# A change to a kernel

A Trainium2 kernel in Tile for eight cores. Each change is traced through the code before it is run; then its result is given, and at the end why.

## The inputs

From the reference program:

~~~python
kernel_name = 'mk_adaln_d1_jaxref_r4_c55e5d'
_drawn_inputs = setup_float32
def setup_float32(seed: int=0):
    np.random.seed(seed)
    _w = jnp.asarray
    def _L0_attn_setup():
        import jax, jax.numpy as jnp
        import numpy as np
        B, T = (4, 512)
        D_MODEL = 256
        N_HEADS = 8
        HEAD_DIM = 64
        KV_LRANK = 64
        def _orthogonalize_per_head(w):
            chunks = w.reshape(N_HEADS, HEAD_DIM, D_MODEL)
            def ns(m):
                A = m @ m.T
                Bm = 1.5 * jnp.eye(HEAD_DIM, dtype=m.dtype) - 0.5 * A
                return Bm @ m
            return jax.vmap(ns)(chunks).reshape(w.shape)
        key = jax.random.key(0)
        ks = jax.random.split(key, 6)
        def lin(k, out_dim, in_dim):
            bound = 1.0 / np.sqrt(in_dim)
            return jax.random.uniform(k, (out_dim, in_dim), jnp.float32, -bound, bound)
        Wq = _orthogonalize_per_head(lin(ks[0], N_HEADS * HEAD_DIM, D_MODEL))
        return {'x': jax.random.normal(ks[1], (B, T, D_MODEL), jnp.float32), 'Wq': Wq, 'Wkv_down': lin(ks[2], KV_LRANK, D_MODEL), 'Wk_up': lin(ks[3], N_HEADS * HEAD_DIM, KV_LRANK), 'Wv_up': lin(ks[4], N_HEADS * HEAD_DIM, KV_LRANK), 'Wo': lin(ks[5], D_MODEL, N_HEADS * HEAD_DIM)}
    _L0_attn_in = _L0_attn_setup()
    def _L0_ffn_setup():
        import jax, jax.numpy as jnp
        import numpy as np
        R = 64
        key = jax.random.key(0)
        k1, k2, k3 = jax.random.split(key, 3)
        B, S, D_IN, D_OUT = (8, 1024, 256, 256)
        x = jax.random.normal(k1, (B, S, D_IN), dtype=jnp.float32)
        weight = jax.random.normal(k2, (D_OUT, D_IN), dtype=jnp.float32) * (1.0 / np.sqrt(D_IN))
        disha = jax.random.normal(k3, (R, D_OUT), dtype=jnp.float32) * 0.01
        return {'x': x, 'weight': weight, 'disha': disha}
    _L0_ffn_in = _L0_ffn_setup()
    _L0_c = _w((lambda *s: np.random.randn(*s).astype(np.float32) * 0.05)(16, 256))
    _L0_wmod = _w((lambda *s: np.random.randn(*s).astype(np.float32) * 0.05)(256, 6 * 256) * 256 ** (-0.5))
    _d = {'L0_attn_x': _L0_attn_in['x'], 'L0_attn_Wq': _L0_attn_in['Wq'], 'L0_attn_Wkv_down': _L0_attn_in['Wkv_down'], 'L0_attn_Wk_up': _L0_attn_in['Wk_up'], 'L0_attn_Wv_up': _L0_attn_in['Wv_up'], 'L0_attn_Wo': _L0_attn_in['Wo'], 'L0_ffn_weight': _L0_ffn_in['weight'], 'L0_ffn_disha': _L0_ffn_in['disha'], 'L0_c': _L0_c, 'L0_wmod': _L0_wmod}
    _x0 = _d['L0_attn_x']
    _d['L0_attn_x'] = jax.random.normal(jax.random.fold_in(jax.random.key(0), 1), (16, 1024, 256), dtype=_x0.dtype)
    del _x0
    return _d
def setup_float32(seed=0):
    import zlib
    import numpy as np
    out = dict(_drawn_inputs(seed))
    spreads = {}
    factors = {'L0_attn_Wq': 8.0,
     'L0_attn_Wkv_down': 8.0,
     'L0_attn_Wk_up': 8.0,
     'L0_attn_Wv_up': 8.0,
     'L0_attn_Wo': 8.0,
     'L0_ffn_weight': 5.997,
     'L0_ffn_disha': 37.496}
    for name, (base, spread) in spreads.items():
        noise = np.random.default_rng([zlib.crc32(name.encode()), seed]).standard_normal(out[name].shape)
        drawn = base * np.exp(spread * noise) if base else spread * noise
        out[name] = jnp.asarray(drawn.astype(out[name].dtype))
    for name, factor in factors.items():
        out[name] = (out[name] * factor).astype(out[name].dtype)
    return out
def setup_inputs():
    return {k: jnp.asarray(v).astype(jnp.bfloat16) for k, v in setup_float32(0).items()}
~~~

## The kernel

This version passes the check below.

~~~python
import concourse.tile as tile
from concourse import bass, mybir
from concourse.libnrt import (
    PhysicalAddress,
    get_dma_mask_from_physical,
    logical_to_physical_core_id,
)
from concourse.masks import make_identity
F32 = mybir.dt.float32
F16 = mybir.dt.float16
BF = mybir.dt.bfloat16
ACT = mybir.ActivationFunctionType
ALU = mybir.AluOpType
AX = mybir.AxisListType
ENG = mybir.EngineType
N_B = 2
EPS = 1e-5
def input_shard_spec():
    eight = ("core_a", "core_b", "hbm")
    return {
        "L0_attn_x": (eight, None, None),
        "L0_c": (eight, None),
    }
def kernel(tc, ins, outs):
    nc = tc.nc
    x = ins["L0_attn_x"]
    out = outs[0]
    with (
        tc.sbuf_pool(name="const", bufs=1) as const,
        tc.sbuf_pool(name="work", bufs=2) as work,
        tc.psum_pool(name="mx", bufs=2) as mxp,
        tc.psum_pool(name="sp", bufs=1) as sp,
        tc.psum_pool(name="acc", bufs=2) as accp,
    ):
        _body(tc, nc, ins, x, out, const, work, mxp, sp, accp)
def _body(tc, nc, ins, x, out, const, work, mxp, sp, accp):
    V, S, G, T = nc.vector, nc.scalar, nc.gpsimd, nc.tensor
    def ring():
        return mxp.tile([128, 2, 512], F32, tag="mx", name="mx")
    def acc(shape, dt=F32):
        return accp.tile(shape, dt, tag="acc", name="acc")
    warm = const.tile([128, 512], F16, name="warm")
    V.memset(warm[:], 0.0)
    def keep_warm(n, cols=512):
        t = ring()
        for _ in range(n):
            T.matmul(
                t[:, 0, 0:cols], lhsT=warm[:, 0:128], rhs=warm[:, 0:cols],
                start=True, stop=True,
            )
    xs = [const.tile([128, 4, 256], BF, name=f"x_{f}") for f in range(4)]
    def load_x(f):
        b, qh = divmod(f, 2)
        nc.sync.dma_start(
            xs[f][:],
            x[b, qh * 512 : (qh + 1) * 512, :].rearrange("(p t) d -> p t d", t=4),
        )
    cT = const.tile([128, 2, N_B], BF, name="cT")
    with nc.allow_non_contiguous_dma(reason="512 values of c, transposed"):
        for b in range(N_B):
            nc.scalar.dma_start(
                cT[:, :, b], ins["L0_c"][b, :].rearrange("(k p) -> p k", p=128)
            )
    S.preload_act_table_set("natural_log_exp_and_others")
    load_x(0)
    load_x(1)
    wd = const.tile([64, 256], BF, name="wd")
    nc.sync.dma_start(wd[:], ins["L0_attn_Wkv_down"][:, :])
    wmod = const.tile([128, 2, 1536], BF, name="wmod")
    wmod_v = ins["L0_wmod"].rearrange("(k p) n -> p k n", p=128)
    nc.sync.dma_start(wmod[:, :, 0:512], wmod_v[:, :, 0:512])
    wq = const.tile([128, 4, 256], BF, name="wq")
    nc.sync.dma_start(wq[:], ins["L0_attn_Wq"].rearrange("(k p) n -> p k n", p=128))
    wk = const.tile([128, 4, 64], BF, name="wk")
    nc.sync.dma_start(wk[:], ins["L0_attn_Wk_up"].rearrange("(k p) n -> p k n", p=128))
    load_x(2)
    load_x(3)
    nc.sync.dma_start(wmod[:, :, 512:1536], wmod_v[:, :, 512:1536])
    wo = const.tile([128, 2, 512], BF, name="wo")
    nc.sync.dma_start(wo[:], ins["L0_attn_Wo"].rearrange("(k p) n -> p k n", p=128))
    wv = const.tile([128, 4, 64], BF, name="wv")
    nc.sync.dma_start(wv[:], ins["L0_attn_Wv_up"].rearrange("(k p) n -> p k n", p=128))
    wf = const.tile([128, 2, 256], BF, name="wf")
    nc.sync.dma_start(wf[:], ins["L0_ffn_weight"].rearrange("(k p) n -> p k n", p=128))
    dish = const.tile([128, 256], BF, name="dish")
    for i in range(2):
        nc.sync.dma_start(dish[i * 64 : (i + 1) * 64, :], ins["L0_ffn_disha"][:, :])
    idf = const.tile([128, 128], F32, name="idf")
    make_identity(nc, idf[:])
    id16 = const.tile([128, 128], F16, name="id16")
    G.tensor_copy(id16[:], idf[:])
    idb = const.tile([128, 128], BF, name="idb")
    G.tensor_copy(idb[:], idf[:])
    ones = const.tile([128, 128], F16, name="ones")
    G.memset(ones[:], 0.0)
    G.memset(ones[0:1, :], 16.0)
    G.memset(ones[64:65, :], 16.0)
    N_M = 2
    mrow = []
    m16 = []
    for i in range(N_M):
        t = const.tile([128, 512], F16, name=f"mrow{i}")
        G.memset(t[:], 0.0)
        mrow.append(t)
        t = const.tile([128, 32], F16, name=f"m16_{i}")
        G.memset(t[:], 0.0)
        m16.append(t)
    def stats(src, mv, k):
        st = work.tile([128, 6], F32, tag="bnst", name="bnst", bufs=4)
        V.bn_stats(st[:], src)
        V.bn_aggr(mv[:, k, :], st[:])
    def rstd_of(mv, rs, ks):
        ln = work.tile([128, 8], F32, tag="lnv", name="lnv")
        S.activation(ln[:, ks], mv[:, ks, 1], ACT.Ln, bias=eps_t[:, 0:1])
        S.activation(rs[:, ks], ln[:, ks], ACT.Exp, scale=-0.5)
    eps_t = const.tile([128, 1], F32, name="eps_t")
    V.memset(eps_t[:], EPS)
    xn = [None, None]
    lnst = {}
    def ln1_stats(b, half):
        if half == 0:
            mv = work.tile([128, 8, 2], F32, tag="mv1", name="mv1")
            rs = work.tile([128, 8], F32, tag="rs1", name="rs1")
            nb = work.tile([128, 8], F32, tag="nb1", name="nb1")
            lnst[b] = mv, rs, nb
            xn[b] = work.tile([128, 8, 256], F16, tag="xn", name="xn", bufs=1)
        mv, rs, nb = lnst[b]
        for k in range(half * 4, half * 4 + 4):
            stats(xs[b * 2 + half][:, k % 4, :], mv, k)
        ks = slice(half * 4, half * 4 + 4)
        rstd_of(mv, rs, ks)
        V.scalar_tensor_tensor(
            nb[:, ks], mv[:, ks, 0], -1.0, rs[:, ks], ALU.mult, ALU.mult
        )
    def ln1_norm(b, half, on_act):
        mv, rs, nb = lnst[b]
        for i in range(4):
            k = half * 4 + i
            src = xs[b * 2 + half][:, i, :]
            if i in on_act:
                S.activation(
                    xn[b][:, k, :], src, ACT.Identity,
                    scale=rs[:, k : k + 1], bias=nb[:, k : k + 1],
                )
            else:
                V.tensor_scalar(
                    xn[b][:, k, :], src, mv[:, k, 0:1], rs[:, k : k + 1],
                    ALU.subtract, ALU.mult,
                )
    sil = const.tile([128, 2, N_B], F32, name="sil")
    sil_b = const.tile([128, 3, 2, N_B], BF, name="sil_b")
    modT = const.tile([128, 4, 2, N_B], F32, name="modT")
    gate = const.tile([128, 2, N_B, 256], F32, name="gate")
    def silu_c():
        cf = work.tile([128, 2, N_B], F32, tag="cf", name="cf", bufs=1)
        V.tensor_copy(cf[:], cT[:])
        e = work.tile([128, 2, N_B], F32, tag="ce", name="ce", bufs=1)
        V.tensor_scalar_max(e[:], cf[:], -80.0)
        S.activation(e[:], e[:], ACT.Exp, scale=-1.0)
        V.tensor_scalar_add(e[:], e[:], 1.0)
        V.reciprocal(e[:], e[:])
        V.tensor_mul(sil[:], cf[:], e[:])
        rem = work.tile([128, 2, N_B], F32, tag="crem", name="crem", bufs=1)
        V.tensor_copy(sil_b[:, 0], sil[:])
        V.tensor_sub(rem[:], sil[:], sil_b[:, 0])
        V.tensor_copy(sil_b[:, 1], rem[:])
        V.tensor_sub(rem[:], rem[:], sil_b[:, 1])
        V.tensor_copy(sil_b[:, 2], rem[:])
        G.tensor_copy(rep[:], sil_b[:].unsqueeze(4).to_broadcast([128, 3, 2, N_B, 128]))
    rep = work.tile([128, 3, 2, N_B, 128], BF, tag="x1b", name="silrep", bufs=1)
    def modulation_T(js):
        ps = acc([128, 2, 2, N_B])
        for i, j in enumerate(js):
            blk = (0, 1, 3, 4)[j]
            for c in range(2):
                n = 0
                for k in range(2):
                    for s in range(2):
                        T.matmul(
                            ps[:, i, c, :],
                            lhsT=wmod[:, k, blk * 256 + c * 128 : blk * 256 + (c + 1) * 128],
                            rhs=sil_b[:, s, k, :],
                            start=n == 0, stop=n == 3,
                        )
                        n += 1
        for i, j in enumerate(js):
            V.tensor_scalar_add(modT[:, j], ps[:, i], float(j % 2))
    scratch = []
    def gates(b, j):
        ps = acc([128, 256])
        blk = (2, 5)[j]
        n = 0
        for k in range(2):
            for s in range(3):
                T.matmul(
                    ps[:], lhsT=rep[:, s, k, b, :],
                    rhs=wmod[:, k, blk * 256 : (blk + 1) * 256],
                    start=n == 0, stop=n == 5,
                )
                n += 1
        if not scratch:
            scratch.append(work.tile([128, 4, 256], F32, tag="xn", name="scr", bufs=1))
        g = scratch[0][:, j, :]
        S.copy(g, ps[:])
        pos = work.tile([128, 256], F32, tag="oT", name="gpos")
        neg = work.tile([128, 256], F32, tag="oT", name="gneg")
        G.tensor_scalar_max(pos[:], g, 0.25)
        G.tensor_scalar_min(neg[:], g, -0.25)
        G.tensor_scalar(g, g, 0.0, None, ALU.is_ge)
        G.tensor_sub(pos[:], pos[:], neg[:])
        G.tensor_mul(pos[:], pos[:], g)
        G.tensor_add(gate[:, j, b, :], pos[:], neg[:])
    wdT = const.tile([128, 2, 128], F16, name="wdT")
    A = const.tile([128, 2, 4, 2, 64], F16, name="A")
    Bg = [const.tile([128, 4, 256], F16, name=f"Bg{b}") for b in range(N_B)]
    sbrow = [const.tile([128, 256], F32, name=f"sbrow{b}") for b in range(N_B)]
    avg = const.tile([128, 128], F16, name="avg")
    G.memset(avg[:], 1.0 / 256.0)
    W2g = [const.tile([128, 2, 256], F16, name=f"W2g{b}") for b in range(N_B)]
    def weights_q():
        ps = acc([128, 2, 64], BF)
        for k in range(2):
            T.transpose(ps[:, k, :], wd[:, k * 128 : (k + 1) * 128], idb[0:64, 0:64])
        for i in range(2):
            S.copy(wdT[:, :, i * 64 : (i + 1) * 64], ps[:])
        pa = ring()
        for h in range(2):
            for c in range(2):
                for p in range(4):
                    T.matmul(
                        pa[:, h, c * 256 + p * 64 : c * 256 + (p + 1) * 64],
                        lhsT=wq[h * 64 : (h + 1) * 64, p, c * 128 : (c + 1) * 128],
                        rhs=wk[h * 64 : (h + 1) * 64, p, :],
                        start=True, stop=True,
                    )
        for h in range(2):
            S.mul(
                A[:, :, :, h, :],
                pa[:, h, :].rearrange("d (c p r) -> d c p r", c=2, p=4),
                0.125,
            )
    woT = const.tile([128, 4, 256], BF, name="woT")
    W2 = const.tile([128, 2, 256], F32, name="W2")
    Bw = {}
    def w_oT(half):
        ps = acc([128, 2, 256], BF)
        for j in range(2):
            for o in range(2):
                T.transpose(
                    ps[:, j, o * 128 : (o + 1) * 128],
                    wo[:, o, (half * 2 + j) * 128 : (half * 2 + j + 1) * 128],
                    idb[:],
                )
        S.copy(woT[:, half * 2 : half * 2 + 2, :], ps[:])
    def w_2():
        ps = acc([128, 2, 256], BF)
        for c in range(2):
            for o in range(2):
                T.transpose(
                    ps[:, c, o * 128 : (o + 1) * 128],
                    wf[:, o, c * 128 : (c + 1) * 128], idb[:],
                )
        S.copy(W2[:], ps[:])
        G.tensor_tensor(
            W2[:], W2[:], dish[:].unsqueeze(1).to_broadcast([128, 2, 256]), ALU.add
        )
    def w_B(half):
        if half == 0:
            Bw[0] = const.tile([128, 4, 256], F16, name="Bw")
        pb = acc([128, 2, 256])
        for j in range(2):
            p = half * 2 + j
            for h in range(2):
                hs = slice(h * 64, (h + 1) * 64)
                T.matmul(
                    pb[hs, j, :],
                    lhsT=wv[hs, p, :], rhs=woT[hs, p, :], start=True, stop=True,
                )
        S.copy(Bw[0][:, half * 2 : half * 2 + 2, :], pb[:])
    def w_Bg(b):
        for half in range(2):
            hs = slice(half * 2, half * 2 + 2)
            G.tensor_tensor(
                Bg[b][:, hs], Bw[0][:, hs],
                gate[:, 0, b, :].unsqueeze(1).to_broadcast([128, 2, 256]), ALU.mult,
            )
    wg_ = {}
    def w_f0(b):
        wg = work.tile([128, 2, 256], F32, tag="x1h", name="wg", bufs=1)
        wg_[b] = wg
        G.tensor_tensor(
            wg[:], W2[:],
            gate[:, 1, b, :].unsqueeze(1).to_broadcast([128, 2, 256]), ALU.mult,
        )
        w16 = work.tile([128, 2, 256], F16, tag="w16", name="w16", bufs=1)
        G.tensor_copy(w16[:], wg[:])
        rep2 = work.tile([128, 2, 128], F16, tag="sbrep", name="sbrep", bufs=1)
        G.tensor_copy(rep2[:], modT[:, 2, :, b].unsqueeze(2).to_broadcast([128, 2, 128]))
        for c in range(2):
            G.tensor_scalar(
                wg[:, c, :], wg[:, c, :], modT[:, 3, c, b : b + 1], None, ALU.mult
            )
        w16c = work.tile([128, 2, 256], F16, tag="w16c", name="w16c", bufs=1)
        G.tensor_copy(w16c[:], wg[:])
        wg_[b] = wg, w16, rep2, w16c
    def w_f1(b):
        wg, w16, rep2, w16c = wg_[b]
        ps = acc([128, 2, 256])
        for c in range(2):
            T.matmul(
                ps[:, 0, :], lhsT=rep2[:, c, :], rhs=w16[:, c, :],
                start=c == 0, stop=c == 1,
            )
        for c in range(2):
            T.matmul(
                ps[:, 1, :], lhsT=avg[:], rhs=w16c[:, c, :], start=c == 0, stop=c == 1
            )
        S.copy(sbrow[b][:], ps[:, 0, :])
        cm = scratch[0][:, 2, :]
        S.copy(cm, ps[:, 1, :])
        G.tensor_tensor(
            W2g[b][:], wg[:], cm.unsqueeze(1).to_broadcast([128, 2, 256]), ALU.subtract
        )
    hT, latd, lat16, latn = {}, {}, {}, {}
    def prep_hT(b, half):
        if half == 0:
            hT[b] = work.tile([128, 2, 1024], F16, tag="hT", name="hT")
        ps = acc([128, 2, 512], F16)
        for c in range(2):
            for k in range(4):
                T.transpose(
                    ps[:, c, k * 128 : (k + 1) * 128],
                    xn[b][:, half * 4 + k, c * 128 : (c + 1) * 128], id16[:],
                )
        for c in range(2):
            o = hT[b][:, c, half * 512 : (half + 1) * 512]
            if c == 0:
                V.tensor_scalar(
                    o, ps[:, c], modT[:, 1, c, b : b + 1], modT[:, 0, c, b : b + 1],
                    ALU.mult, ALU.add,
                )
            else:
                S.activation(
                    o, ps[:, c], ACT.Identity,
                    scale=modT[:, 1, c, b : b + 1], bias=modT[:, 0, c, b : b + 1],
                )
    lf = {}
    def prep_lat(b, th):
        if th == 0:
            lat16[b] = work.tile([128, 1024], F16, tag="lat16", name="lat16")
            lf[b] = work.tile([128, 1024], F32, tag="x1", name="lf")
        sl = slice(th * 512, (th + 1) * 512)
        ps = acc([128, 512])
        for c in range(2):
            T.matmul(
                ps[:], lhsT=wdT[:, c, :], rhs=hT[b][:, c, sl], start=c == 0, stop=c == 1
            )
        if b == 0:
            V.tensor_scalar_mul(lat16[b][:, sl], ps[:], 1.0 / 16.0)
        else:
            S.mul(lat16[b][:, sl], ps[:], 1.0 / 16.0)
        S.copy(lf[b][:, sl], ps[:])
    def prep_diff(b):
        d = work.tile([128, 1024], F16, tag="latd", name="latd")
        latd[b] = d
        eff = work.tile([128, 128], F32, tag="eff", name="eff", bufs=1)
        for c in range(8):
            sl = slice(c * 128, (c + 1) * 128)
            if c == 0:
                G.tensor_copy(d[:, sl], lf[b][:, sl])
                G.tensor_copy(eff[:], d[:, sl])
                continue
            G.tensor_sub(d[:, sl], lf[b][:, sl], eff[:])
            if c < 7:
                G.tensor_add(eff[:], eff[:], d[:, sl])
    def prep_latn(b):
        ln = work.tile([128, 8, 65], F16, tag="latn", name="latn")
        latn[b] = ln
        ps = acc([128, 8, 64])
        for k in range(8):
            for c in range(2):
                T.matmul(
                    ps[:, k, :], lhsT=hT[b][:, c, k * 128 : (k + 1) * 128],
                    rhs=wdT[:, c, 0:64], start=c == 0, stop=c == 1,
                )
        G.memset(ln[:, :, 64:65], 1.0)
        S.copy(ln[:, :, 0:64], ps[:])
    units = [(b, qh, p) for b in range(N_B) for qh in range(2) for p in range(4)]
    NU = len(units)
    qT, mp, P, O = {}, {}, {}, {}
    On = {}
    mt = {}
    HS = (slice(0, 64), slice(64, 128))
    def is_half(u):
        return u >= NU - 4
    def half_of(u):
        k = u - (NU - 4)
        return (k % 2) * 2, (k // 2) * 2
    def on_view(u, h):
        b, qh, p = units[u]
        o = On[(b, qh)]
        if is_half(u):
            p0, t0 = half_of(u)
            return o[:, t0 : t0 + 2, p0 * 2 : p0 * 2 + 4, :].rearrange(
                "q t (i h) r -> q h i t r", h=2
            )[:, h]
        return o[:, :, p * 2 + h, :]
    def o_view(u, o):
        if is_half(u):
            return o.rearrange("q (i t) r -> q i t r", i=2)
        return o
    def rc_view(u, r):
        if is_half(u):
            return r.rearrange("q (i t) -> q i t", i=2).unsqueeze(3).to_broadcast(
                [128, 2, 2, 64]
            )
        return r.unsqueeze(2).to_broadcast([128, 4, 64])
    def q_proj(u):
        b, qh, p = units[u]
        ps = acc([128, 512])
        parts = [(p, 0, 512)]
        if is_half(u):
            p0, t0 = half_of(u)
            parts = [(p0, t0 * 128, 256), (p0 + 1, t0 * 128, 256)]
        for i, (pp, q0, n) in enumerate(parts):
            for c in range(2):
                T.matmul(
                    ps[:, i * n : (i + 1) * n],
                    lhsT=A[:, c, pp, :, :].rearrange("d h r -> d (h r)"),
                    rhs=hT[b][:, c, qh * 512 + q0 : qh * 512 + q0 + n],
                    start=c == 0, stop=c == 1,
                )
        q = work.tile([128, 512], F16, tag="qT", name="qT", bufs=8)
        S.copy(q[:], ps[:])
        qT[u] = q
    def max_mm(u, i, h):
        b, qh, p = units[u]
        t, kh = i // 2, i % 2
        if (u, i) not in mt:
            mt[(u, i)] = mxp.tile([128, 2, 512], F32, tag="mx", name="mx")
        T.matmul(
            mt[(u, i)][:, h, :], lhsT=qT[u][HS[h], t * 128 : (t + 1) * 128],
            rhs=lat16[b][HS[h], kh * 512 : (kh + 1) * 512], start=True, stop=True,
        )
    def max_red(u, i):
        t, kh = i // 2, i % 2
        if i == 0:
            mp[u] = work.tile([128, 2, 2, 4], F32, tag="mp", name="mp", bufs=3)
        V.tensor_reduce(mp[u][:, kh, :, t], mt.pop((u, i))[:], AX.X, ALU.max, negate=True)
    def max_out(u):
        m = m16[u % N_M]
        V.tensor_tensor(
            m[:].rearrange("p (t e) -> p e t", e=8)[:, 0:2],
            mp[u][:, 0], mp[u][:, 1], ALU.min,
        )
    def max_rows(u):
        m = m16[u % N_M]
        mT = work.tile([128, 32], F16, tag="mT", name="mT", bufs=3)
        V.transpose(mT[:], m[:])
        for h in range(2):
            nc.sync.dma_start(
                mrow[u % N_M][h * 64 : h * 64 + 1, :].rearrange(
                    "o (n i) -> o n i", n=16
                ),
                mT[:].rearrange("(n e) i -> e n i", e=8)[h],
            )
    def m_add(u, h):
        T.matmul(
            sbank[h][:], lhsT=ones[HS[h], :], rhs=mrow[u % N_M][HS[h], :],
            start=True, stop=False, skip_group_check=True,
        )
    sbank = [sp.tile([128, 512], F32, name=f"sbank{h}") for h in range(2)]
    def st_mm(u, c, h):
        b, qh, p = units[u]
        hs = HS[h]
        if c == 0:
            if h == 0:
                P[u] = work.tile([128, 8, 2, 512], F16, tag="P", name="P", bufs=2)
        T.matmul(
            sbank[h][:].rearrange("k (b t i) -> k b t i", b=4, t=4),
            lhsT=latd[b][hs, c * 128 : (c + 1) * 128],
            rhs=qT[u][hs, :].rearrange("r (t b i) -> r b t i", t=4, b=4),
            start=False, stop=True, skip_group_check=True,
        )
    def st_exp(u, c, h):
        S.activation(
            P[u][:, c, h, :].rearrange("k (t b i) -> k b t i", t=4, b=4),
            sbank[h][:].rearrange("k (b t i) -> k b t i", b=4, t=4), ACT.Exp,
        )
    def p_tile(u, ks, c, h, t):
        return P[u][ks, c, h, t * 128 : (t + 1) * 128]
    def av_mm(u, half, ts):
        b, qh, p = units[u]
        if half == 0 and 0 in ts:
            O[u] = [acc([128, 4, 65]) for h in range(2)]
        for t in ts:
            for c in range(8):
                for h in (half, 1 - half):
                    ks = HS[h ^ half]
                    T.matmul(
                        O[u][h][:, t, :], lhsT=p_tile(u, ks, c, h, t),
                        rhs=latn[b][ks, c, :],
                        start=half == 0 and c == 0 and t == 0,
                        stop=half == 1 and c == 7, skip_group_check=True,
                    )
    O_last = []
    def warm_o(n):
        for _ in range(n):
            T.matmul(
                O_last[0][:, 0, 260:512], lhsT=warm[:, 0:128], rhs=warm[:, 0:252],
                start=False, stop=True, skip_group_check=True,
            )
    def av_stream(u, cs):
        b, qh, p = units[u]
        if 0 in cs:
            t = ring()
            O_last.append(t)
            O[u] = [t[:, h, 0:260].rearrange("q (t r) -> q t r", t=4) for h in range(2)]
        for c in cs:
            for h in range(2):
                for t in range(4):
                    T.matmul(
                        O[u][h][:, t, :], lhsT=p_tile(u, slice(0, 128), c, h, t),
                        rhs=latn[b][:, c, :],
                        start=c == 0 and t == 0, stop=c == 7, skip_group_check=True,
                    )
    of_ = {}
    def o_copy(u, h):
        if h == 0:
            of_[u] = work.tile([128, 2, 4, 65], F32, tag="of", name="of")
        S.copy(of_[u][:, h], O[u][h][:])
    def o_norm(u):
        b, qh, p = units[u]
        if p == 0:
            On[(b, qh)] = work.tile([128, 4, 8, 64], F16, tag="On", name="On")
        rc = work.tile([128, 2, 4], F32, tag="rc", name="rc")
        V.reciprocal(rc[:], of_[u][:, :, :, 64])
        for h in range(2):
            G.tensor_tensor(
                on_view(u, h), o_view(u, of_[u][:, h, :, 0:64]), rc_view(u, rc[:, h]),
                ALU.mult,
            )
    def o_direct(u):
        b, qh, p = units[u]
        rc = work.tile([128, 2, 4], F32, tag="rc", name="rc")
        for h in range(2):
            V.reciprocal(rc[:, h], O[u][h][:, :, 64])
        for h in range(2):
            V.tensor_tensor(
                on_view(u, h), o_view(u, O[u][h][:, :, 0:64]), rc_view(u, rc[:, h]),
                ALU.mult,
            )
    def o_last(u):
        b, qh, p = units[u]
        p0, t0 = half_of(u)
        v = O_last[0][:, :, 0:260].rearrange("q h (i t r) -> q t i h r", i=2, t=2)
        rc = work.tile([128, 2, 2, 2], F32, tag="rc", name="rc")
        for tt in range(2):
            V.reciprocal(rc[:, tt], v[:, tt, :, :, 64])
        for tt in range(2):
            V.tensor_tensor(
                On[(b, qh)][:, t0 + tt, p0 * 2 : p0 * 2 + 4, :].rearrange(
                    "q (i h) r -> q i h r", i=2
                ),
                v[:, tt, :, :, 0:64],
                rc[:, tt].unsqueeze(3).to_broadcast([128, 2, 2, 64]), ALU.mult,
            )
    outsb = {}
    gbuf = [const.tile([128, 7, 4, 256], BF, name=f"gbuf{f}") for f in range(4)]
    oT, x1, x1h, x1b, x1T, mv2, rs2 = {}, {}, {}, {}, {}, {}, {}
    def ph_tr(f, tt, on_dve=False):
        b, qh = divmod(f, 2)
        ps = acc([128, 2, 4, 128], F16)
        for j in range(2):
            for p in range(4):
                T.transpose(
                    ps[:, j, p, :],
                    On[(b, qh)][:, tt * 2 + j, p * 2 : p * 2 + 2, :].rearrange(
                        "q h r -> q (h r)"
                    ),
                    id16[:],
                )
        oT[(f, tt)] = work.tile([128, 2, 4, 128], F16, tag="oT", name="oT")
        if on_dve:
            V.tensor_copy(oT[(f, tt)][:], ps[:])
            return
        S.copy(oT[(f, tt)][:, 0], ps[:, 0])
        after.append(lambda: S.copy(oT[(f, tt)][:, 1], ps[:, 1]))
    after = []
    def ph_op(f, t, ps=None, later=False):
        b, qh = divmod(f, 2)
        if t == 0:
            x1h[f] = work.tile([128, 4, 256], F16, tag="x1h", name="x1h", bufs=1)
            x1b[f] = work.tile([128, 4, 256], F32, tag="x1b", name="x1b", bufs=1)
            mv2[f] = work.tile([128, 8, 2], F32, tag="mv2", name="mv2")
            rs2[f] = work.tile([128, 8], F32, tag="rs2", name="rs2")
        po = acc([128, 256])[:] if ps is None else ps
        if not later:
            T.matmul(po, lhsT=idb[:], rhs=xs[f][:, t, :], start=True, stop=False)
        for p in range(4):
            T.matmul(
                po, lhsT=oT[(f, t // 2)][:, t % 2, p, :], rhs=Bg[b][:, p, :],
                start=later and p == 0, stop=p == 3,
            )
        if not later:
            S.copy(x1h[f][:, t, :], po)
            G.tensor_tensor(x1b[f][:, t, :], x1h[f][:, t, :], sbrow[b][:], ALU.add)
    def ph_add(f, t, po):
        b = f // 2
        V.tensor_tensor(x1h[f][:, t, :], po, xs[f][:, t, :], ALU.add)
        G.tensor_tensor(x1b[f][:, t, :], x1h[f][:, t, :], sbrow[b][:], ALU.add)
    def ph_op2(f, ts):
        r = ring()
        for j, t in enumerate(ts):
            ph_op(f, t, r[:, j, 0:256], True)
        for j, t in enumerate(ts):
            ph_add(f, t, r[:, j, 0:256])
    def ph_xt2(f, ts):
        r = ring()
        n = len(ts)
        ps = r[:, 0, :].bitcast(F16).rearrange("q (c i) -> q c i", c=2)[:, :, 0 : n * 128]
        if f not in x1T:
            x1T[f] = work.tile([128, 2, 512], F16, tag="x1T", name="x1T", bufs=1)
        for c in range(2):
            for i, t in enumerate(ts):
                T.transpose(
                    ps[:, c, i * 128 : (i + 1) * 128],
                    x1h[f][:, t, c * 128 : (c + 1) * 128], id16[:],
                )
        V.tensor_copy(x1T[f][:, :, ts[0] * 128 : (ts[-1] + 1) * 128], ps)
    def ph_ff2(f, ts):
        r = ring()
        b = f // 2
        if f not in outsb:
            outsb[f] = (
                xs[0] if f == 3
                else work.tile([128, 4, 256], BF, tag="ob", name="ob", bufs=3)
            )
        for i, t in enumerate(ts):
            pf = r[:, i // 2, (i % 2) * 256 : (i % 2 + 1) * 256]
            for c in range(2):
                T.matmul(
                    pf, lhsT=x1T[f][:, c, t * 128 : (t + 1) * 128],
                    rhs=W2g[b][:, c, :], start=c == 0, stop=c == 1,
                )
        for i, t in enumerate(ts):
            pf = r[:, i // 2, (i % 2) * 256 : (i % 2 + 1) * 256]
            V.scalar_tensor_tensor(
                outsb[f][:, t, :], pf, rs2[f][:, t : t + 1], x1b[f][:, t, :],
                ALU.mult, ALU.add,
            )
    def ph_st(f, ts):
        for t in ts:
            st = work.tile([128, 6], F32, tag="bnst", name="bnst", bufs=4)
            V.bn_stats(st[:], x1h[f][:, t, :])
            st_[(f, t)] = st
        for t in ts:
            V.bn_aggr(mv2[f][:, t, :], st_[(f, t)][:])
    st_ = {}
    def ph_rs(f, tts):
        rstd_of(mv2[f], rs2[f], slice(tts[0] * 2, tts[-1] * 2 + 2))
    def ph_xt(f, tts=(0, 1)):
        n = len(tts)
        ps = acc([128, 2, n * 256], F16)
        for c in range(2):
            for i in range(2 * n):
                T.transpose(
                    ps[:, c, i * 128 : (i + 1) * 128],
                    x1h[f][:, tts[0] * 2 + i, c * 128 : (c + 1) * 128], id16[:],
                )
        if f not in x1T:
            x1T[f] = work.tile([128, 2, 512], F16, tag="x1T", name="x1T", bufs=1)
        cs = slice(tts[0] * 256, tts[0] * 256 + n * 256)
        if n == 1:
            S.copy(x1T[f][:, :, cs], ps[:])
            return
        S.copy(x1T[f][:, 0, cs], ps[:, 0])
        after.append(lambda: S.copy(x1T[f][:, 1, cs], ps[:, 1]))
    def ph_ff(f, tt):
        b, qh = divmod(f, 2)
        if tt == 0:
            outsb[f] = work.tile([128, 4, 256], BF, tag="ob", name="ob", bufs=3)
        pf = acc([128, 2, 256])
        for j in range(2):
            t = tt * 2 + j
            for c in range(2):
                T.matmul(
                    pf[:, j, :], lhsT=x1T[f][:, c, t * 128 : (t + 1) * 128],
                    rhs=W2g[b][:, c, :], start=c == 0, stop=c == 1,
                )
        for j in range(2):
            t = tt * 2 + j
            V.scalar_tensor_tensor(
                outsb[f][:, t, :], pf[:, j, :], rs2[f][:, t : t + 1], x1b[f][:, t, :],
                ALU.mult, ALU.add,
            )
    L = {}
    def lp_tr():
        ps = acc([128, 2, 2, 128], F16)
        for j in range(2):
            for p in range(2):
                T.transpose(
                    ps[:, j, p, :],
                    On[(1, 1)][:, 2 + j, p * 2 : p * 2 + 2, :].rearrange(
                        "q h r -> q (h r)"
                    ),
                    id16[:],
                )
        oT[(3, 1)] = work.tile([128, 2, 4, 128], F16, tag="oT", name="oT")
        V.tensor_copy(oT[(3, 1)][:, :, 0:2, :], ps[:])
    def lp_op(t, p):
        T.matmul(
            L["po"][:, t % 2, 0:256], lhsT=oT[(3, 1)][:, t % 2, p, :],
            rhs=Bg[1][:, p, :], start=False, stop=p == 3, skip_group_check=True,
        )
    def lp_x():
        L["po"] = ring()
        for t in (2, 3):
            T.matmul(
                L["po"][:, t % 2, 0:256], lhsT=idb[:], rhs=xs[3][:, t, :],
                start=True, stop=False, skip_group_check=True,
            )
    def lp_ops():
        for t in (2, 3):
            for p in range(2):
                lp_op(t, p)
    def last_phase(cc):
        f, b, qh = 3, 1, 1
        po = L["po"]
        def tr(t):
            ps = acc([128, 2, 128], F16)
            for i in range(2):
                T.transpose(
                    ps[:, i, :],
                    On[(b, qh)][:, t, 4 + i * 2 : 6 + i * 2, :].rearrange(
                        "q h r -> q (h r)"
                    ),
                    id16[:],
                )
            (S.copy if t == 3 else V.tensor_copy)(oT[(3, 1)][:, t % 2, 2:4, :], ps[:])
        def x1(t):
            S.copy(x1h[f][:, t, :], po[:, t % 2, 0:256])
            G.tensor_tensor(x1b[f][:, t, :], x1h[f][:, t, :], sbrow[b][:], ALU.add)
        def xt(t):
            ps = sbank[t % 2][:].bitcast(F16)[:, 0:256].rearrange("q (c i) -> q c i", c=2)
            for c in range(2):
                T.transpose(ps[:, c, :], x1h[f][:, t, c * 128 : (c + 1) * 128], id16[:])
            S.copy(x1T[f][:, :, t * 128 : (t + 1) * 128], ps)
        def ff(t):
            pf = acc([128, 256])
            for c in range(2):
                T.matmul(
                    pf[:], lhsT=x1T[f][:, c, t * 128 : (t + 1) * 128],
                    rhs=W2g[b][:, c, :], start=c == 0, stop=c == 1,
                )
            V.scalar_tensor_tensor(
                outsb[f][:, t, :], pf[:], rs2[f][:, t : t + 1],
                x1b[f][:, t, :], ALU.mult, ALU.add,
            )
        tr(2)
        tr(3)
        for t in (2, 3):
            for p in (2, 3):
                lp_op(t, p)
        keep_warm(1, 512)
        x1(2)
        x1(3)
        ph_st(3, (2, 3))
        xt(2)
        rstd_of(mv2[f], rs2[f], slice(2, 4))
        xt(3)
        ff(2)
        exchange(cc, 5, (4,))
        ff(3)
        exchange(cc, 6, (5, 6))
    pieces = [(0, 0, 4), (1, 0, 4), (2, 0, 2), (2, 2, 2), (3, 0, 2), (3, 2, 1), (3, 3, 1)]
    def exchange(cc, send_i, store_is, part=None):
        def logical(arm, r):
            return logical_to_physical_core_id(
                arm.logical - arm.logical % 8 + r,
                arm.node_id_4 if hasattr(arm, "node_id_4") else 0,
                trn_type="TRN2",
            )
        for arm in tc.SwitchCoreId([ENG.Pool, ENG.SP], n=128):
            me = arm.logical % 8
            if me and send_i is not None:
                f, t0, nt = pieces[send_i]
                dst = logical(arm, 0)
                pa = PhysicalAddress.from_phys(dst, node_id=arm.pa.node_id)
                cc.remote_dma(
                    gbuf[f][:, me - 1, t0 : t0 + nt], outsb[f][:, t0 : t0 + nt],
                    remote_sem=cc.sems[send_i], local_sem=cc.sems[len(pieces)], pid=pa.pnc, routing_id=pa.rid,
                    dma_engine_mask=get_dma_mask_from_physical(arm.pa.phys, dst),
                )
                if send_i == len(pieces) - 1:
                    n = bin(get_dma_mask_from_physical(arm.pa.phys, dst)).count("1")
                    cc.wait_inc(
                        cc.sems[len(pieces)], n * len(pieces),
                        acquire_for_writing=[outsb[i][:] for i in range(4)],
                        block_collective=True,
                    )
            if not me:
                if send_i == 0:
                    cc.wait_entry_barrier(synchronizes=[gbuf[0][:]])
                for i in store_is:
                    f, t0, nt = pieces[i]
                    ts = slice(t0, t0 + nt)
                    view = out.rearrange("(r b) (q p t) d -> b q p r t d", b=N_B, q=2, t=4)[
                        f // 2, f % 2
                    ]
                    total = 0
                    for k in range(1, 8):
                        mask = get_dma_mask_from_physical(logical(arm, k), arm.pa.phys)
                        total += bin(mask).count("1")
                    if part == 0:
                        nc.sync.dma_start(view[:, 0, ts], outsb[f][:, ts])
                    if part != 1:
                        cc.wait_inc(cc.sems[i], total, acquire=[gbuf[f][:, :, ts]])
                    lo, hi = (0, 7) if part is None else ((0, 3), (3, 7))[part]
                    if part is None:
                        nc.sync.dma_start(view[:, 0, ts], outsb[f][:, ts])
                    nc.sync.dma_start(
                        view[:, 1 + lo : 1 + hi, ts].rearrange("p r t d -> p r (t d)"),
                        gbuf[f][:, lo:hi, ts].rearrange("p r t d -> p r (t d)"),
                    )
    LAG = 13
    misc = {}
    def at(g, f, *args):
        misc.setdefault(g, []).append((f, args))
    def slot(u, c):
        return LAG + 8 * u + c
    with tc.collective(
        replica_groups=[list(range(8))], shared_outs=[g[:] for g in gbuf],
        sems=len(pieces) + 1,
    ) as cc:
        keep_warm(14)
        silu_c()
        ln1_stats(0, 0)
        ln1_norm(0, 0, (0, 1, 2, 3))
        ln1_stats(0, 1)
        modulation_T((0, 1))
        prep_hT(0, 0)
        ln1_norm(0, 1, (3,))
        weights_q()
        prep_hT(0, 1)
        for th in range(2):
            prep_lat(0, th)
        q_proj(0)
        prep_diff(0)
        ln1_stats(1, 0)
        ln1_stats(1, 1)
        at(0, q_proj, 1)
        at(1, ln1_norm, 1, 0, (0, 1, 2, 3))
        at(1, prep_latn, 0)
        at(2, ln1_norm, 1, 1, (0, 1, 2, 3))
        at(2, q_proj, 2)
        at(3, prep_hT, 1, 0)
        at(4, prep_hT, 1, 1)
        at(5, prep_lat, 1, 0)
        at(6, prep_lat, 1, 1)
        at(6, prep_diff, 1)
        at(7, prep_latn, 1)
        for u in range(3, 8):
            at(5 + u, q_proj, u)
        at(slot(0, 5), gates, 0, 0)
        at(slot(0, 6), gates, 0, 1)
        at(slot(0, 7), w_oT, 0)
        at(slot(1, 5), w_oT, 1)
        at(slot(1, 6), w_2)
        at(slot(1, 7), modulation_T, (2, 3))
        at(slot(2, 5), w_B, 0)
        at(slot(2, 6), w_B, 1)
        at(slot(2, 6), w_Bg, 0)
        at(slot(2, 7), gates, 1, 0)
        at(slot(2, 7), w_f0, 0)
        at(slot(3, 5), gates, 1, 1)
        at(slot(3, 6), w_f1, 0)
        at(slot(3, 6), w_Bg, 1)
        at(slot(3, 7), w_f0, 1)
        at(slot(4, 7), w_f1, 1)
        for u, u0, c0 in zip(
            range(8, NU), (4, 4, 6, 8, 8, 8, 11, 12), (5, 6, 7, 5, 6, 7, 7, 6)
        ):
            at(slot(u0, c0), q_proj, u)
        for f, v, ops, ff in (
            (0, 5, ((5, 7), (6, 5), (6, 6), (6, 6)), ((7, 6), (7, 7))),
            (1, 9, ((9, 7), (10, 5), (10, 6), (10, 7)), ((11, 6), (12, 5))),
        ):
            at(slot(v, 5), ph_tr, f, 0)
            at(slot(v, 6), ph_tr, f, 1)
            for t in range(4):
                at(slot(*ops[t]), ph_op, f, t)
                at(slot(*ops[t]) + 1 + (ops[t] == ops[t - 1]), ph_st, f, (t,))
            at(slot(v + 2, 2), ph_rs, f, (0, 1))
            at(slot(v + 2, 5), ph_xt, f)
            at(slot(*ff[0]), ph_ff, f, 0)
            at(slot(*ff[1]), ph_ff, f, 1)
            at(slot(*ff[1]), exchange, cc, f, ())
            at(slot(v + 5, 0), exchange, cc, None, (f,), 0)
            at(slot(v + 6, 0), exchange, cc, None, (f,), 1)
        at(slot(13, 5), ph_tr, 2, 0)
        at(slot(13, 6), ph_tr, 2, 1)
        at(slot(13, 7), ph_op, 2, 0)
        at(slot(14, 0), ph_st, 2, (0,))
        at(slot(14, 3), ph_op2, 2, (1, 2))
        at(slot(14, 3), ph_st, 2, (1, 2))
        at(slot(14, 4), ph_op2, 2, (3,))
        at(slot(14, 4), ph_st, 2, (3,))
        at(slot(14, 5), ph_xt2, 2, (0, 1, 2, 3))
        at(slot(14, 5), ph_rs, 2, (0, 1))
        at(slot(14, 6), ph_ff2, 2, (0, 1))
        at(slot(14, 6), exchange, cc, 2, ())
        at(slot(14, 6), ph_tr, 3, 0, True)
        at(slot(14, 7), ph_ff2, 2, (2, 3))
        at(slot(14, 7), exchange, cc, 3, ())
        at(slot(15, 0), ph_op2, 3, (0, 1))
        at(slot(15, 0), ph_st, 3, (0, 1))
        at(slot(15, 1), ph_xt2, 3, (0, 1))
        at(slot(15, 2), ph_rs, 3, (0,))
        at(slot(15, 5), ph_ff2, 3, (0, 1))
        at(slot(15, 5), exchange, cc, 4, (2, 3))
        at(slot(15, 6), lp_tr)
        at(slot(15, 6), lp_x)
        at(slot(15, 7), lp_ops)
        with tc.manual_schedule(engines={ENG.PE, ENG.Activation, ENG.DVE, ENG.SP}):
            for g in range(LAG + NU * 8):
                m = divmod(g, 8) if g < NU * 8 else None
                st = divmod(g - LAG, 8) if g >= LAG else None
                u, c = st or (0, 0)
                if u and c in (1, 2):
                    av_mm(u - 1, 0, (c * 2 - 2, c * 2 - 1))
                if st and c == 0:
                    m_add(u, 0)
                    if m:
                        max_mm(*m, 1)
                    st_mm(u, c, 0)
                    m_add(u, 1)
                    st_exp(u, c, 0)
                    if m:
                        max_mm(*m, 0)
                    st_mm(u, c, 1)
                else:
                    if st:
                        st_mm(u, c, 0)
                    if m:
                        max_mm(*m, 1)
                    if st:
                        st_exp(u, c, 0)
                        st_mm(u, c, 1)
                    if m:
                        max_mm(*m, 0)
                if m:
                    max_red(*m)
                    if m[1] == 0 and m[0]:
                        max_out(m[0] - 1)
                    if m[1] == 1 and m[0]:
                        max_rows(m[0] - 1)
                    if g == NU * 8 - 1:
                        max_out(NU - 1)
                        max_rows(NU - 1)
                if st:
                    st_exp(u, c, 1)
                if u and c in (3, 4):
                    av_mm(u - 1, 1, (c * 2 - 6, c * 2 - 5))
                    if c == 4 and u < NU - 2:
                        o_copy(u - 1, 0)
                    if c == 4 and u >= NU - 2:
                        o_direct(u - 1)
                if u and c == 5 and u < NU - 2:
                    o_copy(u - 1, 1)
                if u and c == 6 and u < NU - 2:
                    o_norm(u - 1)
                if u == NU - 1 and c:
                    av_stream(u, (c - 1,))
                    if c > 5:
                        warm_o(1)
                todo = after[:]
                del after[:]
                for f in todo:
                    f()
                for f, args in misc.get(g, ()):
                    f(*args)
            av_stream(NU - 1, (7,))
            o_last(NU - 1)
            last_phase(cc)
~~~

## The check

Each version is built for the chip and then run in the instruction-level simulator with its race detector on. The run must end, and the outputs must be finite and agree with the reference within bounds. A version can fail by a data race, a semaphore race, a deadlock, NaN or inf, wrong values, a read of memory that it has not written, or a refusal by the build. The simulator fills memory that was never written with NaN and refuses most reads of bytes that still belong to an earlier tile. Tile gives a tile its slot at its first write; tiles of one tag take their slots in the order in which the code first writes them, while other ready work may be reordered; a deadlock over slots is found when the kernel is built. The race detector takes semaphore waits and drains, with what follows from them, as order. Queue order serves between TensorE's matmuls and transposes, except in the row-tile case below; on another engine it does not order a compute instruction's write after an earlier compute instruction's read, whatever the distance. It also counts as data races, when nothing orders them, two engines on one PSUM bank and 32-partition quadrant, reads included; two matmuls from different row tiles of one tiling mode into one bank and quadrant; and two Pool instructions in which different Q7 cores both read or both write the same 16 partitions, the cores being counted from each operand's start partition. A wait on an engine's compute instruction covers its earlier compute instructions. Most reads of SBUF or PSUM bytes last written under another tensor's name are refused, padding included.

## Change 1, to the kernel above

~~~diff
--- before.py
+++ after.py
@@ -198,6 +198,8 @@
                     start=n == 0, stop=n == 5,
                 )
                 n += 1
+                if n % 2 == 0:
+                    yield
         if not scratch:
             scratch.append(work.tile([128, 4, 256], F32, tag="xn", name="scr", bufs=1))
         g = scratch[0][:, j, :]
@@ -251,6 +253,7 @@
                     wo[:, o, (half * 2 + j) * 128 : (half * 2 + j + 1) * 128],
                     idb[:],
                 )
+        yield
         S.copy(woT[:, half * 2 : half * 2 + 2, :], ps[:])
     def w_2():
         ps = acc([128, 2, 256], BF)
@@ -260,6 +263,7 @@
                     ps[:, c, o * 128 : (o + 1) * 128],
                     wf[:, o, c * 128 : (c + 1) * 128], idb[:],
                 )
+        yield
         S.copy(W2[:], ps[:])
         G.tensor_tensor(
             W2[:], W2[:], dish[:].unsqueeze(1).to_broadcast([128, 2, 256]), ALU.add
@@ -276,6 +280,7 @@
                     pb[hs, j, :],
                     lhsT=wv[hs, p, :], rhs=woT[hs, p, :], start=True, stop=True,
                 )
+            yield
         S.copy(Bw[0][:, half * 2 : half * 2 + 2, :], pb[:])
     def w_Bg(b):
         for half in range(2):
@@ -311,10 +316,12 @@
                 ps[:, 0, :], lhsT=rep2[:, c, :], rhs=w16[:, c, :],
                 start=c == 0, stop=c == 1,
             )
+        yield
         for c in range(2):
             T.matmul(
                 ps[:, 1, :], lhsT=avg[:], rhs=w16c[:, c, :], start=c == 0, stop=c == 1
             )
+        yield
         S.copy(sbrow[b][:], ps[:, 0, :])
         cm = scratch[0][:, 2, :]
         S.copy(cm, ps[:, 1, :])
@@ -430,6 +437,8 @@
                     rhs=hT[b][:, c, qh * 512 + q0 : qh * 512 + q0 + n],
                     start=c == 0, stop=c == 1,
                 )
+                if n == 512 or c:
+                    yield
         q = work.tile([128, 512], F16, tag="qT", name="qT", bufs=8)
         S.copy(q[:], ps[:])
         qT[u] = q
@@ -580,6 +589,7 @@
                     ),
                     id16[:],
                 )
+            yield
         oT[(f, tt)] = work.tile([128, 2, 4, 128], F16, tag="oT", name="oT")
         if on_dve:
             V.tensor_copy(oT[(f, tt)][:], ps[:])
@@ -587,13 +597,32 @@
         S.copy(oT[(f, tt)][:, 0], ps[:, 0])
         after.append(lambda: S.copy(oT[(f, tt)][:, 1], ps[:, 1]))
     after = []
-    def ph_op(f, t, ps=None, later=False):
-        b, qh = divmod(f, 2)
-        if t == 0:
+    def ph_op1(f, t):
+        ph_alloc(f)
+        b = f // 2
+        po = acc([128, 256])
+        T.matmul(po[:], lhsT=idb[:], rhs=xs[f][:, t, :], start=True, stop=False)
+        for p in range(4):
+            T.matmul(
+                po[:], lhsT=oT[(f, t // 2)][:, t % 2, p, :], rhs=Bg[b][:, p, :],
+                start=False, stop=p == 3,
+            )
+            if p % 2:
+                yield
+        S.copy(x1h[f][:, t, :], po[:])
+        G.tensor_tensor(x1b[f][:, t, :], x1h[f][:, t, :], sbrow[b][:], ALU.add)
+        yield
+        yield
+        ph_st(f, (t,))
+    def ph_alloc(f):
+        if f not in x1h:
             x1h[f] = work.tile([128, 4, 256], F16, tag="x1h", name="x1h", bufs=1)
             x1b[f] = work.tile([128, 4, 256], F32, tag="x1b", name="x1b", bufs=1)
             mv2[f] = work.tile([128, 8, 2], F32, tag="mv2", name="mv2")
             rs2[f] = work.tile([128, 8], F32, tag="rs2", name="rs2")
+    def ph_op(f, t, ps=None, later=False):
+        b, qh = divmod(f, 2)
+        ph_alloc(f)
         po = acc([128, 256])[:] if ps is None else ps
         if not later:
             T.matmul(po, lhsT=idb[:], rhs=xs[f][:, t, :], start=True, stop=False)
@@ -668,6 +697,7 @@
                     ps[:, c, i * 128 : (i + 1) * 128],
                     x1h[f][:, tts[0] * 2 + i, c * 128 : (c + 1) * 128], id16[:],
                 )
+            yield
         if f not in x1T:
             x1T[f] = work.tile([128, 2, 512], F16, tag="x1T", name="x1T", bufs=1)
         cs = slice(tts[0] * 256, tts[0] * 256 + n * 256)
@@ -688,6 +718,7 @@
                     pf[:, j, :], lhsT=x1T[f][:, c, t * 128 : (t + 1) * 128],
                     rhs=W2g[b][:, c, :], start=c == 0, stop=c == 1,
                 )
+            yield
         for j in range(2):
             t = tt * 2 + j
             V.scalar_tensor_tensor(
@@ -827,12 +858,33 @@
     misc = {}
     def at(g, f, *args):
         misc.setdefault(g, []).append((f, args))
+    queue = []
+    def point():
+        todo = after[:]
+        del after[:]
+        for f in todo:
+            f()
+        while queue:
+            try:
+                next(queue[0])
+                return
+            except StopIteration:
+                queue.pop(0)
+    def flush():
+        while queue or after:
+            point()
+    def run(gen):
+        for _ in gen:
+            pass
     def slot(u, c):
         return LAG + 8 * u + c
     with tc.collective(
         replica_groups=[list(range(8))], shared_outs=[g[:] for g in gbuf],
         sems=len(pieces) + 1,
     ) as cc:
+        def later(f, *args):
+            f(*args)
+            yield
         keep_warm(14)
         silu_c()
         ln1_stats(0, 0)
@@ -845,7 +897,7 @@
         prep_hT(0, 1)
         for th in range(2):
             prep_lat(0, th)
-        q_proj(0)
+        run(q_proj(0))
         prep_diff(0)
         ln1_stats(1, 0)
         ln1_stats(1, 1)
@@ -889,19 +941,17 @@
             at(slot(v, 5), ph_tr, f, 0)
             at(slot(v, 6), ph_tr, f, 1)
             for t in range(4):
-                at(slot(*ops[t]), ph_op, f, t)
-                at(slot(*ops[t]) + 1 + (ops[t] == ops[t - 1]), ph_st, f, (t,))
+                at(slot(*ops[t]), ph_op1, f, t)
             at(slot(v + 2, 2), ph_rs, f, (0, 1))
             at(slot(v + 2, 5), ph_xt, f)
             at(slot(*ff[0]), ph_ff, f, 0)
             at(slot(*ff[1]), ph_ff, f, 1)
-            at(slot(*ff[1]), exchange, cc, f, ())
+            at(slot(*ff[1]), later, exchange, cc, f, ())
             at(slot(v + 5, 0), exchange, cc, None, (f,), 0)
             at(slot(v + 6, 0), exchange, cc, None, (f,), 1)
         at(slot(13, 5), ph_tr, 2, 0)
         at(slot(13, 6), ph_tr, 2, 1)
-        at(slot(13, 7), ph_op, 2, 0)
-        at(slot(14, 0), ph_st, 2, (0,))
+        at(slot(13, 7), ph_op1, 2, 0)
         at(slot(14, 3), ph_op2, 2, (1, 2))
         at(slot(14, 3), ph_st, 2, (1, 2))
         at(slot(14, 4), ph_op2, 2, (3,))
@@ -936,6 +986,7 @@
                     st_mm(u, c, 0)
                     m_add(u, 1)
                     st_exp(u, c, 0)
+                    point()
                     if m:
                         max_mm(*m, 0)
                     st_mm(u, c, 1)
@@ -946,6 +997,7 @@
                         max_mm(*m, 1)
                     if st:
                         st_exp(u, c, 0)
+                        point()
                         st_mm(u, c, 1)
                     if m:
                         max_mm(*m, 0)
@@ -974,12 +1026,13 @@
                     av_stream(u, (c - 1,))
                     if c > 5:
                         warm_o(1)
-                todo = after[:]
-                del after[:]
-                for f in todo:
-                    f()
                 for f, args in misc.get(g, ()):
-                    f(*args)
+                    gen = f(*args)
+                    if gen is not None:
+                        queue.append(gen)
+                point()
+                if g < LAG or c == 0 or u >= NU - 2:
+                    flush()
             av_stream(NU - 1, (7,))
             o_last(NU - 1)
             last_phase(cc)
~~~

### Trace

1. Hunks in order.
 - `gates`: yields after every second matmul; acc tile held open.
 - `w_oT`, `w_2`: a yield between the transposes and the `S.copy` into `woT`, `W2`.
 - `w_B`: a yield after each `j`, before `S.copy(Bw[0]...)`.
 - `w_f1`: yields after each matmul pair, before the `sbrow`, `cm`, `W2g` work.
 - `q_proj`: a yield per part, before the `qT` copy.
 - `ph_tr`: a yield per `j`, then the `oT` copies, the second through `after`.
 - `ph_op1`, `ph_alloc`: new; `ph_op1` ends with `ph_st`.
 - `ph_xt`: a yield per `c`, then the `x1T` copies, the second through `after`.
 - `ph_ff`: a yield per `j`.
 - `queue`, `point`, `flush`, `run`, `later`: a FIFO of generators, advanced one yield per `point`.
 - The schedule: `ph_op1` replaces `ph_op` plus `ph_st`, `exchange` of pieces 0 and 1 goes through `later`, and `run(q_proj(0))` drains the first projection.
 - The loop: a `point()` between the two `st_mm` calls, another after misc, and a `flush()` for `g < LAG`, `c == 0` or `u >= NU - 2`.

2. Do the open acc tiles clash with O, given two slots of tag acc? `av_mm(u - 1, 0, ...)` first writes two acc tiles at c = 1. For u < NU - 2 they are released by `o_copy` at c = 4 and c = 5, for the last two u by `o_direct` at c = 4. Generators enter at c = 5, 6 and 7, after `o_copy(u - 1, 1)` in the code, and `flush()` at c = 0 empties the queue before the next c = 1. At most one queued tile is open at a time, and the immediate `modulation_T` at slot(1, 7) takes the other slot and finishes inside its own call. No slot cycle arises here.

3. Does `gates` deliver in time for its readers? `gates(0, 0)` and `gates(0, 1)` are queued at slot(0, 5) and slot(0, 6); slot(1, 0) flushes. The first reader of `gate` is at slot(2, 6). `w_oT(0)` and `w_oT(1)` are finished by slot(1, 0) and slot(2, 0), so `woT` is complete for `w_B` at slot(2, 5). `W2` is likewise finished by the flush at slot(2, 0), before `w_f0` at slot(2, 7). These are in order.

4. Does `w_B` finish before `w_Bg(0)`? Both `w_B, 1` and `w_Bg, 0` are registered at slot(2, 6). `w_Bg` contains no yield, so `gen = f(*args)` runs its whole body at that moment and returns None, whereas calling `w_B` only makes a generator. By hand, with the queue empty after slot(2, 0):
 - slot(2, 5): the middle `point()` finds nothing. Misc appends `w_B(0)`. The last `point()` creates `Bw[0]`, runs the two matmuls of j = 0 and stops at the yield.
 - slot(2, 6): the middle `point()` runs j = 1 and stops at the second yield. `S.copy(Bw[0][:, 0:2, :], pb[:])` has not been traced.
 - slot(2, 6) misc: `w_B(1)` is appended unstarted. Then `w_Bg(0)` runs `G.tensor_tensor(Bg[b][:, hs], Bw[0][:, hs], ...)` for halves 0:2 and 2:4.
 - Only the last `point()` of slot(2, 6) resumes `w_B(0)` and traces its copy; `w_B(1)` copies later still.

5. Who else writes `Bw[0]`? The tile comes from `const.tile([128, 4, 256], F16, name="Bw")`, and its only writers are the two `S.copy` calls in `w_B`. No memset covers it. Dependencies follow the traced order, so these Pool reads precede both writes; a later write would be a write after a read, not a producer. Could Pool's freedom to reorder save it? Pool is outside `manual_schedule`, but a reorder does not turn a later write into the source of an earlier read. The bytes are thus read before any write under that name, for all 1024 values per partition. In the earlier code `w_B(1)` ran whole before `w_Bg(0)`, which is why the order was sound there.

6. Is the second half repaired later? `w_Bg` for b = 0 is scheduled once, so `Bg[0]` keeps the product of unwritten memory and the gate. `w_Bg(1)` at slot(3, 6) comes after the flush at slot(3, 0) and reads finished data. Only batch 0 is hit here.

7. Does the `after` mechanism have the same weakness? `point()` empties `after` only at its start, and its `while queue` loop goes on to the next generator after a StopIteration. For f = 0, `ph_xt` is queued at slot(7, 5) and does c = 0 there. The middle point of slot(7, 6) does c = 1. Misc then appends `ph_ff(0, 0)`. The last point resumes `ph_xt`, which traces the copy of `x1T[:, 0]` and appends the copy of `x1T[:, 1]` to `after`; the same call then starts `ph_ff`, whose c = 1 matmul takes `x1T[f][:, 1, ...]` as `lhsT`. That half has no traced write yet. It is a second read before write, met later.

8. Does `ph_op1` suffer likewise from `oT`? Its t = 0 reads `oT[..][:, 0]`, already copied, and t = 1 starts in a later point, which drains `after` first. This one holds.

9. Do `w_f0(1)` and the pending `w_f1(0)` clash over tag x1h with `bufs=1`? At slot(3, 7) `w_f1(0)` is started and the new `wg` is traced before the old one's last Pool reader. Its slot must wait for that reader, which needs nothing from `w_f0(1)`. Whether the scheduler reorders Pool that way is not shown by the printed lines, so nothing rests on it.

10. Weighing. The read in step 4 is fixed by the Python call order and holds on every schedule, on all eight cores; step 7 adds another of the same kind. An alternative is that the missing producer shows as NaN in `Bg[0]`, since unwritten memory is NaN-filled, or as a complaint at build; but the fault itself is a read of a tile that nothing has written. The forecast is a failure by a read of unwritten memory, at `Bw` in `w_Bg(0)`.

Verdict before the run: it reads memory that it has not written, or goes out of bounds (chance of passing: 3 in 100).

### Result

The version read memory that it had not written, or went out of bounds.

~~~text
concourse.bass_interp.WorkerFailure: Worker process crashed during simulation: 1 (exit code 1), 2 (exit code 1), 3 (exit code 1), 4 (exit code 1), 5 (exit code 1), 6 (exit code 1), 7 (exit code 1), 8 (exit code 1)
Worker 1 raised RuntimeError: Attempt to read data for sbuf tensor Bw_1141 (id: 121) accessed memory that's uninitialized
(The other workers' errors are in this exception's `raised`, and on stderr.)
~~~

## Trying a fix

Step 4 found this fault: tensor Bw_1141, worker 1's uninitialized SBUF read, is Bw[0], which w_Bg(0) reads before w_B's copies. Queue w_Bg behind them with later. The same slip is mended at step 7's x1T half in point and at step 9's w_f0(1).

~~~diff
--- before.py
+++ after.py
@@ -865,5 +865,5 @@
         for f in todo:
             f()
-        while queue:
+        while queue and not after:
             try:
                 next(queue[0])
@@ -923,5 +923,5 @@
         at(slot(2, 5), w_B, 0)
         at(slot(2, 6), w_B, 1)
-        at(slot(2, 6), w_Bg, 0)
+        at(slot(2, 6), later, w_Bg, 0)
         at(slot(2, 7), gates, 1, 0)
         at(slot(2, 7), w_f0, 0)
@@ -929,5 +929,5 @@
         at(slot(3, 6), w_f1, 0)
         at(slot(3, 6), w_Bg, 1)
-        at(slot(3, 7), w_f0, 1)
+        at(slot(3, 7), later, w_f0, 1)
         at(slot(4, 7), w_f1, 1)
         for u, u0, c0 in zip(
~~~

FIFO order puts both Bw copies before w_Bg(0) and all of w_f1(0) before w_f0(1); the stop in point puts the second x1T copy before ph_ff. The stop in point leaves at most one queued acc tile open, and every flush at c == 0 still empties queue and after before O takes both slots. Readers of Bg, gate, qT and oT come after those flushes. What remains is a slot or race fault that the first failure hid, which looks unlikely. Chance of passing: 85 in 100.

The patched version passed the check.

The run confirms the three edits together and proves none alone; the patched version was not run on a chip. The patch cures the fault. It gives up one overlap: a `point()` that fills `after` starts no further generator. At `w_f0(1)` no missing write was shown, so that edit may add more order than needed. "Readers of Bg, gate, qT and oT come after those flushes" is false: `w_f0(1)` reads `gate` in the middle `point()` of `slot(4, 0)`, after `gates(1, 1)` in the queue, and `ph_op1(0, 0)` reads `oT` in the last `point()` of `slot(6, 0)`, after `ph_tr(0, 0)` in the queue; both come before that slot's `flush()`, and the order of the queue keeps them sound.

## Why change 1 failed

Rule, from the code and the message: a plain call overtakes a suspended generator, and most reads of SBUF or PSUM need an earlier write. Before change 1, `w_B` ran whole inside its own call, ahead of `w_Bg` in the list of the same slot. The patch gives `w_Bg(0)` a place in the one FIFO behind both `w_B` generators, which moves the read and leaves the check alone. A chip would be harmed too (not run): the later copies are no source for the earlier reads, so `Bg[0]` is built from whatever those bytes held.

The trace in hindsight. Step 4 decided it. Step 1 miscounts `q_proj`: by `if n == 512 or c:` an undivided part of 512 columns yields twice, after each `c`, and only the two parts of a half unit yield once each; the failure does not turn on it. Step 2 is false: "At most one queued tile is open at a time". At `slot(5, 6)` the last `point()` ends `ph_tr(0, 0)` with its second copy still in `after`, then starts `ph_tr(0, 1)`, so two acc tiles are open; two slots still hold them. Step 7's read of `x1T` recounts correctly; the first run stopped earlier and does not show it. The patched version lacks it, since `while queue and not after:` makes `ph_ff` wait for the second copy. Step 9 left Pool reordering open, and the result does not settle it; in the patched version `w_f0(1)` is queued behind `w_f1(0)`.

To carry over. When work is split into generators drained from a queue, check each consumer still called directly, and each copy left in a separate deferred list, against the yield that precedes its producer's write.
